# A change to a kernel

A Trainium2 kernel in raw Bass. Each change is traced through the code before it is run; then its result is given, and at the end why.

## The inputs

The reference program's inputs, by name, type and shape:

~~~text
x: float32 [16, 128, 512]
ctx_2048: float32 [16, 128, 512]
g_xattn: float32 [1]
g_ffn: float32 [1]
L0_xattn_wq: float32 [512, 512]
L0_xattn_bq: float32 [512]
L0_xattn_wkv: float32 [1024, 512]
L0_xattn_bkv: float32 [1024]
L0_xattn_wp: float32 [512, 512]
L0_xattn_bp: float32 [512]
L0_ffn_gate_w: float32 [2048, 512]
L0_ffn_up_w: float32 [2048, 512]
L0_ffn_down_w: float32 [512, 2048]
~~~

## The kernel

This version passes the check below. Parts that the changes do not touch are left out, as marked.

~~~python
from contextlib import ExitStack
import concourse.bass as bass
from concourse import mybir
ALU = mybir.AluOpType
ACT = mybir.ActivationFunctionType
AX = mybir.AxisListType
F32 = mybir.dt.float32
F16 = mybir.dt.float16
BF16 = mybir.dt.bfloat16
U32 = mybir.dt.uint32
I32 = mybir.dt.int32
RMAX = bass.bass_isa.ReduceOp.max
P = 128
D = 512
KB = D // P
TILES = 16
# ... lines 17 to 21 left out
UNITS = INNER // P
CHUNKS = INNER // D
QB = 32
NB = D // QB
# ... lines 26 to 30 left out
FP8_MAX = 448.0
FP8_LEAST = 2.0 ** -6
ROUND_FP8 = 1.5 * 2.0 ** 20
# ... lines 34 to 41 left out
def ge(eng, sem, value):
    if not isinstance(value, int) or value > 0:
        eng.wait_ge(sem, value)
def at(ap, i):
    return ap[:, i] if isinstance(i, int) else ap[:, bass.ds(i, 1)].rearrange("p a n -> p (a n)")
def build(nc, x, ctxT, w_units, wq, wp, wkvT, bqT, bkT, bv, bp, gates, out):
    x1_dram = nc.dram_tensor("x1_scratch", [TILES, P, D], F32, kind="Internal").ap()
    with ExitStack() as top:
        def sb(name, shape, dt, ctx=top):
            return ctx.enter_context(nc.sbuf_tensor(name, shape, dt))
        def sem(name, ctx=top):
            return ctx.enter_context(nc.semaphore(name))
        w_parts = sb("w_parts", [P, 3, UNITS, 2 * D], F16)
# ... lines 55 to 57 left out
        w_norm = sb("w_norm", [P, 3], F32)
# ... lines 59 to 61 left out
        bn2 = sb("bn2", [P, TILES, 6], F32)
        with ExitStack() as attn:
# ... lines 64 to 73 left out
            mean1 = sb("mean1", [P, TILES, 2], F32, attn)
            rstd1 = sb("rstd1", [P, TILES], F32, attn)
# ... lines 76 to 78 left out
def rstd_steps(dve, link, var, eps_var, guess, t, rstd):
    link(dve.tensor_scalar(eps_var, var, LN_EPS, None, ALU.add))
    link(dve.tensor_scalar(guess.bitcast(I32), eps_var.bitcast(I32), 1, None, ALU.arith_shift_right))
    link(dve.tensor_scalar(rstd.bitcast(I32), guess.bitcast(I32), -1.0, RSQRT_GUESS, ALU.mult, ALU.add))
    for _ in range(4):
        link(dve.tensor_tensor(t, rstd, rstd, ALU.mult))
        link(dve.tensor_tensor(t, t, eps_var, ALU.mult))
        link(dve.tensor_scalar(t, t, -0.5, 1.5, ALU.mult, ALU.add))
        link(dve.tensor_tensor(rstd, rstd, t, ALU.mult))
def prepare(nc, r):
    x, w_units, wq, wp, wkvT = r["x"], r["w_units"], r["wq"], r["wp"], r["wkvT"]
    ident, ident16 = r["ident"], r["ident16"]
    identh, wqT, wpT, wkv = r["identh"], r["wqT"], r["wpT"], r["wkv"]
    with ExitStack() as ctx:
        def sb(name, shape, dt):
            return ctx.enter_context(nc.sbuf_tensor(name, shape, dt))
        def sem(name):
            return ctx.enter_context(nc.semaphore(name))
        XS = 4
        raw = sb("w_raw", [P, 2, KB, D], F32)
        rawq = sb("w_rawq", [P, 2, KB, D], BF16)
        xin = sb("x_in", [P, XS, D], F32)
# ... lines 101 to 107 left out
        sw = sb("w_scale", [P, 2 * KB], F32)
# ... lines 109 to 113 left out
        bnst = sb("bnst", [P, TILES, 6], F32)
        nt = [sb(f"newton{k}", [P, TILES], F32) for k in range(3)]
# ... lines 116 to 119 left out
        q_in, p_in, kv_in, small_in = sem("q_in"), sem("p_in"), sem("kv_in"), sem("small_in")
        x_in = [sem(f"x_in{k}") for k in range(XS)]
        f_in = [sem(f"f_in{k}") for k in range(2)]
        f_used, x_used = sem("f_used"), sem("x_used")
        consts, ident_set = sem("consts"), sem("ident_set")
        wq_rounded, w_turned, w_stored = sem("wq_rounded"), sem("w_turned"), sem("w_stored")
        step = sem("prepare_step")
        tanh_done, squared, sqrt_done, reduced, summed = sem("tanh_done"), sem("squared"), sem("sqrt_done"), sem("reduced"), sem("summed")
        diag_set, spread = sem("diag_set"), sem("spread")
        block = ctx.enter_context(nc.Block())
        @block.sync
        def _(sp):
            sp.dma_start(raw[:, 0], wq.rearrange("(b p) k -> p b k", p=P)).then_inc(q_in, 16)
            for dst, src in ((r["bq_sb"], r["bqT"]), (r["bk_sb"], r["bkT"]), (r["bv_sb"], r["bv"]),
                             (r["bpb"], r["bp"]), (g_in, r["gates"])):
                sp.dma_start(dst[:], src).then_inc(small_in, 16)
            sp.dma_start(raw[:, 1], wp.rearrange("(b p) k -> p b k", p=P)).then_inc(p_in, 16)
            for t in range(TILES):
                if t >= XS:
                    sp.wait_ge(x_used, t - XS + 1)
                sp.dma_start(xin[:, t % XS], x[t]).then_inc(x_in[t % XS], 16)
# ... lines 141 to 153 left out
        def _(act):
            act.dma_start(wkv[:], wkvT.rearrange("(b p) n -> p b n", p=P)).then_inc(kv_in, 16)
            def load_squares(n):
                if n >= 2:
                    act.wait_ge(f_used, n - 1)
                src = w_units[4 * (n % 4):4 * (n % 4) + 4, :, n // 4, :]
                act.dma_start(squares[:, n % 2], src.rearrange("i p n -> p i n")).then_inc(f_in[n % 2], 16)
# ... lines 161 to 164 left out
            for n in range(8):
                act.wait_ge(w_turned, n + 1)
                nc.scalar.activation((wqT, wpT)[n // 4][:, n % 4], pT[:, n % 2, 0:D], ACT.Copy).then_inc(w_stored, 1)
# ... lines 168 to 179 left out
        def _(pe):
            pe.wait_ge(consts, 4)
            for n in range(8):
# ... lines 183 to 187 left out
                for row in range(KB):
                    last = nc.tensor.transpose(pT[:, n % 2, row * P:(row + 1) * P],
                                               rawq[:, m, row, b * P:(b + 1) * P], ident16[:])
                last.then_inc(w_turned, 1)
# ... lines 192 to 196 left out
        def _(dve):
            done = [0]
            def link(ins):
                done[0] += 1
                ins.then_inc(step, 1)
                dve.wait_ge(step, done[0])
            for m, came in ((0, q_in), (1, p_in)):
                dve.wait_ge(came, 16)
                s = slice(KB * m, KB * m + KB)
                link(dve.tensor_reduce(amax[:, s], raw[:, m], AX.X, ALU.max, apply_absolute_value=True))
                link(dve.tensor_scalar(sw[:, s], amax[:, s], 1.0 / 127.0, 1e-8, ALU.mult, ALU.max))
                link(dve.reciprocal(rsw[:, s], sw[:, s]))
# ... lines 209 to 212 left out
                link(dve.tensor_scalar(raw[:, m], raw[:, m], -127.0, ROUND_INT, ALU.max, ALU.add))
                dve.tensor_scalar(rawq[:, m], raw[:, m], ROUND_INT, None, ALU.subtract).then_inc(wq_rounded, 1)
# ... lines 215 to 219 left out
            dve.tensor_reduce(r["mask"][:], ident[:].rearrange("p (j d) -> p j d", d=DH), AX.X, ALU.add)
# ... lines 221 to 225 left out
            for t in range(TILES):
                dve.wait_ge(x_in[t % XS], 16 * (t // XS + 1))
                dve.bn_stats(bnst[:, t], xin[:, t % XS]).then_inc(x_used, 1)
            dve.wait_ge(x_used, TILES)
            for t in range(TILES):
# ... lines 231 to 237 left out
            link(dve.tensor_scalar(pow3[:].bitcast(U32), inv3[:].bitcast(U32), EXPONENT, None, ALU.bitwise_and))
            link(dve.reciprocal(inv3[:], pow3[:]))
            link(dve.tensor_scalar(r["w_norm"][:], inv3[:], W_SCALE, None, ALU.mult))
# ... lines 241 to 246 left out
def attention(nc, r):
    x, ctxT, w_units, x1_dram = r["x"], r["ctxT"], r["w_units"], r["x1_dram"]
    ident, ident16, identh, mask = r["ident"], r["ident16"], r["identh"], r["mask"]
    wqT, wpT, wkv, w_parts, w_norm = r["wqT"], r["wpT"], r["wkv"], r["w_parts"], r["w_norm"]
    mean1, rstd1, bn2 = r["mean1"], r["rstd1"], r["bn2"]
    with ExitStack() as ctx:
        def sb(name, shape, dt):
            return ctx.enter_context(nc.sbuf_tensor(name, shape, dt))
        def ps(name, shape, dt):
            return ctx.enter_context(nc.psum_tensor(name, shape, dt))
        def sem(name):
            return ctx.enter_context(nc.semaphore(name))
        xa = sb("xa", [P, D], F32)
        xr = sb("xr", [P, D], F32)
        cT = sb("cT", [P, KB, P], F32)
        xn = sb("xn", [P, D], F32)
# ... lines 263 to 266 left out
        q_tok = sb("q_tok", [P, D], F32)
        k_tok = sb("k_tok", [P, D], F32)
# ... lines 269 to 282 left out
        bst = sb("bst", [P, 6], F32)
        wr = sb("wr", [P, 3, D], F32)
        wm = sb("wm", [P, 3, D], F32)
        wh = sb("wh", [P, 3, 2, D], F16)
        wb = sb("wb", [P, 3, 4, NB], F32)
        pT16 = ps("pT16", [P, 2 * D], BF16)
        pW = ps("pW", [P, 2, D], F16)
        pA = ps("pA", [P, D], F32)
        pTr = ps("pTr", [P, D], F32)
# ... lines 292 to 308 stand in the diff
                ge(sp, S["xn_made"], i)
                sp.dma_start(xa[:], row(x, i)).then_inc(S["x_in"], 16)
# ... lines 311 to 363 stand in the diff
                pe.wait_ge(S["exp_made"], n + 1)
                ge(pe, S["p_out"], n)
                for j in range(HG):
                    last = nc.tensor.transpose(pP[:, j * P:(j + 1) * P], pr[:, g % 2, j], ident[:])
                last.then_inc(S["p_turned"], 1)
            def values(i, g):
                n = GROUPS * i + g
                pe.wait_ge(S["p_out"], n + 1)
                if g == 0:
                    pe.wait_ge(S["v_made"], i + 1)
                if g % 2 == 0:
                    ge(pe, S["o_made"], 2 * i + g // 2)
                for j in range(HG):
                    h, c = HG * g + j, (HG * g + j) % HALF * VW
                    last = nc.tensor.matmul(pO[:, c:c + VW], prT[:, g % 2, j], v[:, h], start=True, stop=True)
# ... lines 379 to 385 stand in the diff
            def mul_q(i):
                pe.wait_ge(S["xqT_made"], i + 1)
                pe.wait_ge(S["k_rows"], i + 1)
                for b in range(KB):
                    last = nc.tensor.matmul(pA[:], xqT[:, b], wqT[:, b], start=b == 0, stop=b == KB - 1)
                last.then_inc(S["q_mul"], 1)
            def mul_k(i, b):
                if b == 0:
                    pe.wait_ge(S["c_in"], 16 * (i + 1))
                    ge(pe, S["v_made"], i)
                    ge(pe, S["y_made"], i - 1)
                last = nc.tensor.matmul(pA[:], cT[:, b], wkv[:, b, 0:D], start=b == 0, stop=b == KB - 1)
                if b == KB - 1:
                    last.then_inc(S["k_mul"], 1)
            def mul_v(i, b):
                if b == 0:
                    pe.wait_ge(S["q_rows"], i + 1)
# ... lines 403 to 469 stand in the diff
                                                bias=mx[:, 1, h:h + 1], scale=SM_SCALE)
                last.then_inc(S["exp_made"], 1)
# ... lines 472 to 481 stand in the diff
                ge(act, S["q_mul"], i)
                nc.scalar.activation(xqT[:], pT16[:, 0:D], ACT.Copy).then_inc(S["xqT_made"], 1)
            def q_out(i):
                act.wait_ge(S["q_mul"], i + 1)
                ge(act, S["q_turned"], i)
                nc.scalar.activation(q_tok[:], pA[:], ACT.Copy, scale=sx[:]).then_inc(S["q_rows"], 1)
            def k_out(i):
                act.wait_ge(S["k_mul"], i + 1)
                ge(act, S["k_turned"], i)
                nc.scalar.activation(k_tok[:], pA[:], ACT.Copy).then_inc(S["k_rows"], 1)
            def q_cols(i):
                act.wait_ge(S["q_turned"], i + 1)
                ge(act, S["scored"], GROUPS * i)
                for b in range(KB):
                    last = nc.scalar.activation(qT[:, b], pTr[:, b * P:(b + 1) * P], ACT.Identity,
                                                bias=r["bq_sb"][:, b:b + 1], scale=r["sq"][:, b:b + 1])
                last.then_inc(S["q_cols"], 1)
            def k_cols(i):
                act.wait_ge(S["k_turned"], i + 1)
                ge(act, S["kd_made"], i)
                for b in range(KB):
                    last = nc.scalar.activation(k_feat[:, b], pTr[:, b * P:(b + 1) * P], ACT.Identity,
# ... lines 504 to 555 stand in the diff
                nc.gpsimd.tensor_tensor(kd[:, :, 0], k_feat[:], mask[:, 0:1].unsqueeze(2).to_broadcast([P, KB, P]), ALU.mult)
                for j in range(1, HG):
                    last = nc.gpsimd.tensor_scalar(kd[:, :, j], k_feat[:], mask[:, j:j + 1], 0.0, ALU.mult, ALU.add)
                last.then_inc(S["kd_made"], 1)
            def biased(i):
                pool.wait_ge(S["xr_in"], 16 * (i + 1))
                nc.gpsimd.tensor_tensor(xr[:], xr[:], r["bpb"][:], ALU.add).then_inc(S["xb_made"], 1)
# ... lines 563 to 591 stand in the diff
                h = slice(HG * g, HG * g + HG)
                dve.wait_ge(S["stat_made"], GROUPS * i + g + 1)
                dve.tensor_scalar(mx[:, 1, h], mx[:, 0, h], -SM_SCALE, None, ALU.mult).then_inc(S["max_made"], 1)
            def normed(i):
                dve.wait_ge(S["x_in"], 16 * (i + 1))
                ge(dve, S["xq_made"], i)
                m, s = at(mean1[:].rearrange("p t c -> p (t c)").rearrange("p (t c) -> p t c", c=2), i), at(rstd1[:].unsqueeze(2), i)
                dve.tensor_scalar(xn[:], xa[:], m[:, 0:1], s, ALU.subtract, ALU.mult).then_inc(S["xn_made"], 1)
            def quantise(i, k, src, amax, scale, recip, dst, count, first, scale_free, dst_free, made):
                sem0, val0 = first
                dve.wait_ge(*((sem0, val0) if k == 0 else (count, 5 * i + k)))
                if k == 0:
                    ins = dve.tensor_reduce(amax, src, AX.X, ALU.max, apply_absolute_value=True)
                elif k == 1:
                    ge(dve, *scale_free)
                    ins = dve.tensor_scalar(scale, amax, 1.0 / 127.0, 1e-8, ALU.mult, ALU.max)
                elif k == 2:
                    ins = dve.reciprocal(recip, scale)
                elif k == 3:
                    ins = dve.tensor_scalar(src, src, recip, 127.0, ALU.mult, ALU.min)
                elif k == 4:
                    ins = dve.tensor_scalar(src, src, -127.0, ROUND_INT, ALU.max, ALU.add)
                else:
                    ge(dve, *dst_free)
                    dve.tensor_scalar(dst, src, ROUND_INT, None, ALU.subtract).then_inc(made, 1)
                    return
                ins.then_inc(count, 1)
            def x_step(i, k):
                quantise(i, k, xn[:], ax[:, 0:1], sx[:], ax[:, 1:2], xq[:], S["ax_made"], (S["xn_made"], i + 1),
                         (S["q_rows"], i), (S["xq_turned"], i), S["xq_made"])
            def o_quant(i, k):
                quantise(i, k, o[:], ao[:, 0:1], so[:], ao[:, 1:2], oq[:], S["o_step"], (S["o_made"], 2 * i + 2),
                         (S["y_made"], i), (S["o_turned"], i), S["oq_made"])
            def v_full(i):
                dve.wait_ge(S["v_mul"], i + 1)
                ge(dve, S["pv_made"], GROUPS * i)
                if isinstance(i, int):
                    dve.wait_ge(S["v_ones"], 1)
                heads = lambda ap: ap.rearrange("p (h d) -> p h d", d=DH)
# ... lines 631 to 659 stand in the diff
                ge(dve, S["o_made"], 2 * i + s)
                dve.reciprocal(rz[:], ov[:, :, DH]).then_inc(S["rz_made"], 1)
                dve.wait_ge(S["rz_made"], 2 * i + s + 1)
                ge(dve, S["oq_made"], i)
                dst = o[:, s * HALF * DH:(s + 1) * HALF * DH].rearrange("p (h d) -> p h d", d=DH)
                dve.tensor_tensor(dst, ov[:, :, 0:DH], rz[:].unsqueeze(2).to_broadcast([P, HALF, DH]),
                                  ALU.mult).then_inc(S["o_made"], 1)
            def finish(i, k):
                if k == 0:
                    dve.wait_ge(S["o_mul"], i + 1)
                    ge(dve, S["x1_out"], 16 * i)
                    ge(dve, S["bn_made"], 2 * i)
                    dve.scalar_tensor_tensor(out=y[:], in0=pA[:], scalar=so[:], in1=r["spb"][:], op0=ALU.mult,
                                             op1=ALU.mult).then_inc(S["y_made"], 1)
                elif k == 1:
                    dve.wait_ge(S["y_made"], i + 1)
                    dve.wait_ge(S["xb_made"], i + 1)
                    dve.tensor_tensor(y[:], y[:], xr[:], ALU.add).then_inc(S["x1_made"], 1)
                elif k == 2:
                    dve.wait_ge(S["x1_made"], i + 1)
                    dve.bn_stats(bst[:], y[:]).then_inc(S["bn_made"], 1)
# ... lines 681 to 708 stand in the diff
    with ExitStack() as ctx:
        def sb(name, shape, dt):
            return ctx.enter_context(nc.sbuf_tensor(name, shape, dt))
        def ps(name, shape, dt):
            return ctx.enter_context(nc.psum_tensor(name, shape, dt))
        def sem(name):
            return ctx.enter_context(nc.semaphore(name))
        x1 = sb("x1", [P, TILES, D], F32)
        stats2 = sb("stats2", [P, TILES, 2], F32)
        rstd2 = sb("rstd2", [P, TILES], F32)
        nt = [sb(f"newton2{k}", [P, TILES], F32) for k in range(3)]
# ... lines 720 to 736 left out
        names = """newton x_norm x_scale x_divided x_round x_scaled x_turned xT_hi_made xT_lo_made
            gated tanh_made up_made h1 h_scale h_divided h_round h_scaled h_turned hT_hi_made hT_lo_made down_made
            out_made"""
        S = {n: sem("f_" + n) for n in names.split()}
        x1_in = [sem(f"f_x1_in{t}") for t in range(4)]
        out_done = [sem(f"f_out{t}") for t in range(2)]
        STEPS = TILES * CHUNKS
# ... lines 744 to 746 left out
        def _(sp):
            for t in range(TILES):
                sp.dma_start(x1[:, t], x1_dram[t]).then_inc(x1_in[t // 4], 16)
            def store(t, slot):
                sp.wait_ge(S["out_made"], t + 1)
                dst = out[t] if isinstance(t, int) else out[bass.ds(t, 1)].rearrange("a p n -> (a p) n")
                sp.dma_start(dst, ob[:, slot]).then_inc(out_done[slot], 16)
            with sp.Fori(0, TILES // 2) as j:
                store(j * 2, 0)
                store(j * 2 + 1, 1)
            for slot in range(2):
                sp.wait_ge(out_done[slot], 16 * TILES // 2)
        def run(eng, step, before):
# ... lines 760 to 762 left out
            with eng.Fori(1, TILES // 2 - 1) as j:
                for c in range(2, PAIR + 2):
                    step(j * PAIR + c, j * 2 + c // CHUNKS, c % CHUNKS, c // CHUNKS % 2, False)
            for c in range(2, PAIR + 2):
                step(STEPS - PAIR + c, TILES - 2 + c // CHUNKS, c % CHUNKS, c // CHUNKS % 2, c >= CHUNKS)
        @block.tensor
        def _(pe):
            def turn_x(t, slot):
                pe.wait_ge(S["x_scaled"], t + 1)
                ge(pe, S["xT_hi_made"], t)
                ge(pe, S["xT_lo_made"], t)
                for b in range(KB):
                    last = nc.tensor.transpose(pX[:, b * P:(b + 1) * P], xb[:, b * P:(b + 1) * P], ident[:])
                last.then_inc(S["x_turned"], 1)
            def gate_up(n, t, c, slot):
# ... lines 778 to 780 left out
                ge(pe, S["h1"], 2 * n - 2)
                ge(pe, S["tanh_made"], n - 1)
                for m, bank in ((0, pG), (1, pU)):
                    parts = [(a, b, w) for b in range(KB) for a, w in ((xT_hi, 0), (xT_hi, 1), (xT_lo, 0))]
                    for k, (a, b, w) in enumerate(parts):
                        rhs = w_parts[:, m, 4 * c:4 * c + 4, w * D + b * P:w * D + (b + 1) * P]
# ... lines 787 to 795 left out
            def down(n, t, c):
# ... lines 797 to 801 left out
                for k, (a, b, w) in enumerate(parts):
                    rhs = w_parts[:, 2, 4 * c:4 * c + 4, w * D + b * P:w * D + (b + 1) * P]
# ... lines 804 to 806 left out
            def step(n, t, c, slot, last_tile):
                inside = not isinstance(n, int) or n < STEPS
                lagged = not isinstance(n, int) or n >= 2
# ... lines 810 to 817 left out
                if c == 2 and inside and not last_tile:
                    turn_x(t + 1, 1 - slot)
            run(pe, step, lambda: turn_x(0, 0))
        @block.scalar
        def _(act):
            def x_high(t, slot):
                act.wait_ge(S["x_turned"], t + 1)
                ge(act, S["up_made"], 4 * (t - 1))
                nc.scalar.activation(xT_hi[:, slot], pX[:], ACT.Copy).then_inc(S["xT_hi_made"], 1)
            def tanh(n, c):
                act.wait_ge(S["gated"], n + 1)
                ge(act, S["h1"], 2 * n - 3)
                nc.scalar.activation(th[:, c % 2], pG[:, c % 2], ACT.Tanh, scale=r["th_scale"][:]).then_inc(S["tanh_made"], 1)
            def h_high(n, c):
                act.wait_ge(S["h_turned"], n + 1)
                ge(act, S["down_made"], n - 1)
                nc.scalar.activation(hT_hi[:, c % 2], pH[:, c % 2], ACT.Copy).then_inc(S["hT_hi_made"], 1)
            def step(n, t, c, slot, last_tile):
                inside = not isinstance(n, int) or n < STEPS
                if not isinstance(n, int) or n >= 2:
# ... lines 838 to 844 left out
        def _(pool):
            def blocks(ap):
                return ap.rearrange("p (b k) -> p b k", k=QB)
            def x_divide(t):
                pool.wait_ge(S["x_scale"], 4 * t + 3)
                nc.gpsimd.tensor_tensor(blocks(xb[:]), blocks(xb[:]), xs[:, 2].unsqueeze(2).to_broadcast([P, NB, QB]),
                                        ALU.mult).then_inc(S["x_divided"], 1)
            def x_multiply(t):
                pool.wait_ge(S["x_round"], 4 * t + 4)
                nc.gpsimd.tensor_tensor(blocks(xb[:]), blocks(xb[:]), xs[:, 3].unsqueeze(2).to_broadcast([P, NB, QB]),
                                        ALU.mult).then_inc(S["x_scaled"], 1)
            def h_divide(n, c):
                pool.wait_ge(S["h_scale"], 4 * n + 3)
                v = blocks(h[:, c % 2])
                nc.gpsimd.tensor_tensor(v, v, hs[:, c % 2, 2].unsqueeze(2).to_broadcast([P, NB, QB]),
                                        ALU.mult).then_inc(S["h_divided"], 1)
            def h_multiply(n, c):
                pool.wait_ge(S["h_round"], 4 * n + 4)
                v = blocks(h[:, c % 2])
                nc.gpsimd.tensor_tensor(v, v, hs[:, c % 2, 3].unsqueeze(2).to_broadcast([P, NB, QB]),
                                        ALU.mult).then_inc(S["h_scaled"], 1)
            def step(n, t, c, slot, last_tile):
                if isinstance(n, int) and n >= STEPS:
# ... lines 868 to 879 left out
        def _(dve):
            done = [0]
            def link(ins):
                done[0] += 1
                ins.then_inc(S["newton"], 1)
                dve.wait_ge(S["newton"], done[0])
            def x_norm(t):
                if isinstance(t, int):
                    dve.wait_ge(x1_in[t // 4], 16 * 4)
                ge(dve, S["x_turned"], t)
                m, s = at(stats2[:], t), at(rstd2[:].unsqueeze(2), t)
                dve.tensor_scalar(xb[:], at(x1, t), m[:, 0:1], s, ALU.subtract, ALU.mult).then_inc(S["x_norm"], 1)
            def scales(src, s, k, count, n, eps, factor):
                if k == 0:
                    ins = dve.tensor_reduce(s[:, 0], src.rearrange("p (b k) -> p b k", k=QB), AX.X, ALU.max,
                                            apply_absolute_value=True)
                elif k == 1:
                    dve.wait_ge(count, 4 * n + 1)
                    ins = dve.tensor_scalar(s[:, 1], s[:, 0], 1.0 / FP8_MAX, eps, ALU.mult, ALU.max)
                elif k == 2:
                    dve.wait_ge(count, 4 * n + 2)
                    ins = dve.reciprocal(s[:, 2], s[:, 1])
# ... lines 902 to 904 left out
            def rounds(v, m, k, count, n, divided):
                if k == 0:
                    dve.wait_ge(divided, n + 1)
                    ge(dve, count, 4 * n)
                    ins = dve.tensor_scalar(m.bitcast(U32), v.bitcast(U32), EXPONENT, None, ALU.bitwise_and)
                elif k == 1:
                    dve.wait_ge(count, 4 * n + 1)
                    ins = dve.tensor_scalar(m, m, FP8_LEAST, ROUND_FP8, ALU.max, ALU.mult)
                elif k == 2:
                    dve.wait_ge(count, 4 * n + 2)
                    ins = dve.tensor_tensor(v, v, m, ALU.add)
                else:
                    dve.wait_ge(count, 4 * n + 3)
                    ins = dve.tensor_tensor(v, v, m, ALU.subtract)
# ... lines 919 to 926 left out
            def x_low(t, slot):
                dve.wait_ge(S["xT_hi_made"], t + 1)
                dve.tensor_tensor(xT_lo[:, slot].rearrange("p b t -> p (b t)"), pX[:],
                                  xT_hi[:, slot].rearrange("p b t -> p (b t)"), ALU.subtract).then_inc(S["xT_lo_made"], 1)
            def gating(n, c, k):
                if k == 0:
                    dve.wait_ge(S["tanh_made"], n + 1)
                    ge(dve, S["h_turned"], n - 1)
                    dve.scalar_tensor_tensor(out=h[:, c % 2], in0=th[:, c % 2], scalar=1.0, in1=pG[:, c % 2],
                                             op0=ALU.add, op1=ALU.mult).then_inc(S["h1"], 1)
                else:
                    dve.wait_ge(S["up_made"], n + 1)
                    dve.wait_ge(S["h1"], 2 * n + 1)
                    dve.tensor_tensor(h[:, c % 2], h[:, c % 2], pU[:, c % 2], ALU.mult).then_inc(S["h1"], 1)
            def h_scales(n, c, k):
                if k == 0:
                    dve.wait_ge(S["h1"], 2 * n + 2)
# ... lines 944 to 947 left out
            def h_low(n, c):
                dve.wait_ge(S["hT_hi_made"], n + 1)
                dve.tensor_tensor(hT_lo[:, c % 2].rearrange("p b t -> p (b t)"), pH[:, c % 2],
                                  hT_hi[:, c % 2].rearrange("p b t -> p (b t)"), ALU.subtract).then_inc(S["hT_lo_made"], 1)
            def result(t, n, slot):
                dve.wait_ge(S["down_made"], n + 1)
                ge(dve, out_done[slot], 8 * (t - slot))
                dve.scalar_tensor_tensor(out=ob[:, slot], in0=pD[:], scalar=r["out_scale"][:], in1=at(x1, t),
                                         op0=ALU.mult, op1=ALU.add).then_inc(S["out_made"], 1)
            def step(n, t, c, slot, last_tile):
                inside = not isinstance(n, int) or n < STEPS
                nxt = inside and not last_tile
                if not isinstance(n, int) or n >= 2:
# ... lines 961 to 978 left out
                if c == 1 and (not isinstance(n, int) or n >= CHUNKS):
                    result(t - 1, n - 2, 1 - slot)
            def before():
                for t in range(TILES):
# ... lines 983 to 994 left out
def kernel(**inputs):
# ... lines 996 to 1005 left out
    arrays = {
        "x": _np.ascontiguousarray(a["x"]),
        "ctxT": _np.ascontiguousarray(a["ctx_2048"].transpose(0, 2, 1)),
        "w_units": _np.ascontiguousarray(_np.stack([gate, up, down], axis=2)),
# ... lines 1010 to 1027 left out
~~~

## The check

Each version is built for the chip and then run in the instruction-level simulator with its race detector on. The run must end, and the outputs must be finite and agree with the reference within bounds. A version can fail by a data race, a semaphore race, a deadlock, NaN or inf, wrong values, a read of memory that it has not written, or a refusal by the build. The simulator fills memory that was never written with NaN and refuses most reads of bytes that still belong to an earlier tile.

## Change 1, to the kernel above

~~~diff
--- before.py
+++ after.py
@@ -292,17 +292,35 @@
         pS = ps("pS", [P, 2, D], F32)
         pP = ps("pP", [P, D], F32)
         pO = ps("pO", [P, D], F32)
-        names = """x_in xr_in c_in w_in0 w_in1 w_in2 x1_out
+        names = """x_in xr_in c_in x1_out
             xn_made ax_made xq_made xq_turned xqT_made q_mul q_rows q_turned q_cols
             k_mul k_rows k_turned k_cols kd_made v_mul v_made v_cleared v_ones
             scored stat_made max_made exp_made p_turned p_out pv_made o_made o_step oq_made o_turned oqT_made
             o_mul y_made xb_made x1_made rz_made bn_made
-            w_max w_step w_divided w_exp w_added w_rounded w_scaled w_hi_made w_lo_made w_turned w_out"""
+            """
+        w_names = "w_in w_max w_step w_divided w_exp w_added w_rounded w_scaled w_hi_made w_lo_made w_turned w_out"
         S = {n: sem("a_" + n) for n in names.split()}
-        w_in = [S["w_in0"], S["w_in1"], S["w_in2"]]
+        SW = [{n: sem(f"a_{n}{u}") for n in w_names.split()} for u in range(3)]
         block = ctx.enter_context(nc.Block())
         def row(t, i):
             return t[i] if isinstance(i, int) else t[bass.ds(i, 1)].rearrange("a p n -> (a p) n")
+        LAG = 2
+        def turns(eng, plan, steps):
+            def turn(i):
+                for token in plan.split():
+                    name = token.rstrip("'")
+                    tile = i - (len(token) - len(name))
+                    if not isinstance(i, int) or 0 <= tile < TILES:
+                        if name[-1].isdigit():
+                            steps[name[:-1]](tile, int(name[-1]))
+                        else:
+                            steps[name](tile)
+            for i in range(LAG + 1):
+                turn(i)
+            with eng.Fori(LAG + 1, TILES) as i:
+                turn(i)
+            for i in range(TILES, TILES + LAG):
+                turn(i)
         @block.sync
         def _(sp):
             def load_x(i):
@@ -311,53 +329,30 @@
             def load_c(i):
                 ge(sp, S["v_mul"], i)
                 sp.dma_start(cT[:], row(ctxT, i).rearrange("(b p) m -> p b m", p=P)).then_inc(S["c_in"], 16)
-            def load_w(i):
-                for u in range(3):
-                    ge(sp, S["w_hi_made"], 3 * i - 2 + u)
-                    ge(sp, S["w_lo_made"], 3 * i - 2 + u)
-                    src = w_units[i, :, u] if isinstance(i, int) else w_units[bass.ds(i, 1), :, u].rearrange("a p n -> (a p) n")
-                    sp.dma_start(wr[:, u], src).then_inc(w_in[u], 16)
+            def load_w(i, u):
+                ge(sp, SW[u]["w_hi_made"], i)
+                ge(sp, SW[u]["w_lo_made"], i)
+                src = w_units[i, :, u] if isinstance(i, int) else w_units[bass.ds(i, 1), :, u].rearrange("a p n -> (a p) n")
+                sp.dma_start(wr[:, u], src).then_inc(SW[u]["w_in"], 16)
+            def load_xr(i):
+                ge(sp, S["x1_made"], i)
+                sp.dma_start(xr[:], row(x, i)).then_inc(S["xr_in"], 16)
             def store(i):
                 sp.wait_ge(S["x1_made"], i + 1)
                 sp.dma_start(row(x1_dram, i), y[:]).then_inc(S["x1_out"], 16)
-            def load_xr(i):
-                ge(sp, S["x1_made"], i)
-                sp.dma_start(xr[:], row(x, i)).then_inc(S["xr_in"], 16)
-            load_x(0)
-            load_c(0)
-            load_w(0)
-            load_xr(0)
-            for i in (0, 1):
-                load_x(i + 1)
-                load_w(i + 1)
-                load_c(i + 1)
-            with sp.Fori(2, TILES - 1) as i:
-                store(i - 2)
-                load_xr(i - 1)
-                load_x(i + 1)
-                load_w(i + 1)
-                load_c(i + 1)
-            for i in range(TILES - 1, TILES + 2):
-                store(i - 2)
-                if i - 1 < TILES:
-                    load_xr(i - 1)
+            steps = {"c": load_c, "x": load_x, "w": load_w, "r": load_xr, "s": store}
+            turns(sp, "c x r' w0 s'' w1 w2", steps)
             sp.wait_ge(S["x1_out"], 16 * TILES)
-        def turns(eng, turn):
-            for i in range(3):
-                turn(i, True, i >= 1, i >= 2)
-            with eng.Fori(3, TILES) as i:
-                turn(i, True, True, True)
-            turn(TILES, False, True, True)
-            turn(TILES + 1, False, False, True)
         @block.tensor
         def _(pe):
+            def next_tile(i):
+                return min(i + 2, TILES) if isinstance(i, int) else i + 2
             def scores(i, g):
                 n = GROUPS * i + g
                 if g == 0:
                     pe.wait_ge(S["q_cols"], i + 1)
                     pe.wait_ge(S["kd_made"], i + 1)
-                if g >= 2:
-                    pe.wait_ge(S["exp_made"], n - 1)
+                ge(pe, S["exp_made"], n - 1)
                 nc.tensor.matmul(pS[:, g % 2], qT[:, g], kd[:, g], start=True, stop=True).then_inc(S["scored"], 1)
             def turn_p(i, g):
                 n = GROUPS * i + g
@@ -379,7 +374,8 @@
                 last.then_inc(S["pv_made"], 1)
             def turn_x(i):
                 pe.wait_ge(S["xq_made"], i + 1)
-                ge(pe, S["oqT_made"], i - 2)
+                ge(pe, S["xqT_made"], i)
+                ge(pe, S["oqT_made"], i - 1)
                 for b in range(KB):
                     last = nc.tensor.transpose(pT16[:, b * P:(b + 1) * P], xq[:, b * P:(b + 1) * P], ident16[:])
                 last.then_inc(S["xq_turned"], 1)
@@ -403,67 +399,50 @@
                 last = nc.tensor.matmul(pA[:], cT[:, b], wkv[:, b, D:2 * D], start=b == 0, stop=b == KB - 1)
                 if b == KB - 1:
                     last.then_inc(S["v_mul"], 1)
-            def turn_rows(i, which):
-                if which == 0:
-                    pe.wait_ge(S["q_rows"], i + 1)
-                    pe.wait_ge(S["k_cols"], i + 1)
-                else:
-                    pe.wait_ge(S["k_rows"], i + 1)
-                    ge(pe, S["q_cols"], i)
-                src = k_tok if which else q_tok
+            def turn_rows(src, made):
                 for b in range(KB):
                     last = nc.tensor.transpose(pTr[:, b * P:(b + 1) * P], src[:, b * P:(b + 1) * P], ident[:])
-                last.then_inc(S["k_turned" if which else "q_turned"], 1)
+                last.then_inc(made, 1)
+            def turn_k(i):
+                pe.wait_ge(S["k_rows"], i + 1)
+                ge(pe, S["q_cols"], i)
+                turn_rows(k_tok, S["k_turned"])
+            def turn_q(i):
+                pe.wait_ge(S["q_rows"], i + 1)
+                pe.wait_ge(S["k_cols"], i + 1)
+                turn_rows(q_tok, S["q_turned"])
             def turn_w(i, u):
-                pe.wait_ge(S["w_lo_made"], 3 * i + u + 1)
-                ge(pe, S["w_out"], 3 * i + u)
+                pe.wait_ge(SW[u]["w_lo_made"], i + 1)
+                if u:
+                    pe.wait_ge(SW[u - 1]["w_out"], i + 1)
+                else:
+                    ge(pe, SW[2]["w_out"], i)
                 for part in range(2):
                     for b in range(KB):
                         last = nc.tensor.transpose(pW[:, part, b * P:(b + 1) * P], wh[:, u, part, b * P:(b + 1) * P], identh[:])
-                last.then_inc(S["w_turned"], 1)
+                last.then_inc(SW[u]["w_turned"], 1)
             def turn_o(i):
                 pe.wait_ge(S["oq_made"], i + 1)
-                if isinstance(i, int) and i + 1 >= TILES:
-                    pe.wait_ge(S["xqT_made"], TILES)
-                else:
-                    pe.wait_ge(S["xqT_made"], i + 2)
+                pe.wait_ge(S["xqT_made"], next_tile(i))
                 for b in range(KB):
                     last = nc.tensor.transpose(pT16[:, b * P:(b + 1) * P], oq[:, b * P:(b + 1) * P], ident16[:])
                 last.then_inc(S["o_turned"], 1)
             def mul_o(i):
                 pe.wait_ge(S["oqT_made"], i + 1)
-                pe.wait_ge(S["v_made"], TILES if isinstance(i, int) and i + 2 > TILES else i + 2)
+                pe.wait_ge(S["v_made"], next_tile(i))
                 for b in range(KB):
                     last = nc.tensor.matmul(pA[:], oqT[:, b], wpT[:, b], start=b == 0, stop=b == KB - 1)
                 last.then_inc(S["o_mul"], 1)
-            def turn(i, new, old, done):
-                b = i - 1
-                plan = """S0 S1 K0 K1 P0 S2 K2 K3 P1 V0 S3 tx V1 mq P2 tk W0 V2 P3 v0 v1 V3 tq W1 v2 v3 to W2 mo"""
-                for name in plan.split():
-                    k, d = name[:-1], name[-1]
-                    if name in ("to", "mo"):
-                        if old:
-                            (turn_o if name == "to" else mul_o)(b)
-                    elif k in ("S", "P", "V"):
-                        if old:
-                            {"S": scores, "P": turn_p, "V": values}[k](b, int(d))
-                    elif new:
-                        if name == "tx":
-                            turn_x(i)
-                        elif name == "mq":
-                            mul_q(i)
-                        elif name in ("tk", "tq"):
-                            turn_rows(i, name == "tk")
-                        else:
-                            {"K": mul_k, "v": mul_v, "W": turn_w}[k](i, int(d))
-            turns(pe, turn)
+            steps = {"S": scores, "P": turn_p, "V": values, "xt": turn_x, "q": mul_q, "k": mul_k, "v": mul_v,
+                     "kt": turn_k, "qt": turn_q, "W": turn_w, "ot": turn_o, "o": mul_o}
+            turns(pe, """P2' W0' P3' V2' V3' W1' k0 k1 k2 k3 xt kt q W2' v0 v1 v2 v3 qt ot' S0 S1 o' S2 P0 S3 P1 V0
+                V1""", steps)
         @block.scalar
         def _(act):
             def exps(i, g):
                 n = GROUPS * i + g
                 act.wait_ge(S["max_made"], n + 1)
-                if g >= 2:
-                    act.wait_ge(S["p_turned"], n - 1)
+                ge(act, S["p_turned"], n - 1)
                 for j in range(HG):
                     h = HG * g + j
                     last = nc.scalar.activation(pr[:, g % 2, j], pS[:, g % 2, j * P:(j + 1) * P], ACT.Exp,
@@ -472,10 +451,7 @@
             def p_copy(i, g):
                 n = GROUPS * i + g
                 act.wait_ge(S["p_turned"], n + 1)
-                if g >= 2:
-                    act.wait_ge(S["pv_made"], n - 1)
-                elif not isinstance(i, int) or i > 0:
-                    act.wait_ge(S["pv_made"], n - 1)
+                ge(act, S["pv_made"], n - 1)
                 nc.scalar.activation(prT[:, g % 2], pP[:], ACT.Copy).then_inc(S["p_out"], 1)
             def xq_out(i):
                 act.wait_ge(S["xq_turned"], i + 1)
@@ -504,52 +480,37 @@
                                                 bias=r["bk_sb"][:, b:b + 1])
                 last.then_inc(S["k_cols"], 1)
             def w_high(i, u):
-                act.wait_ge(S["w_scaled"], 3 * i + u + 1)
-                ge(act, S["w_turned"], 3 * i - 2 + u)
-                nc.scalar.activation(wh[:, u, 0], wr[:, u], ACT.Copy).then_inc(S["w_hi_made"], 1)
+                act.wait_ge(SW[u]["w_scaled"], i + 1)
+                ge(act, SW[u]["w_turned"], i)
+                nc.scalar.activation(wh[:, u, 0], wr[:, u], ACT.Copy).then_inc(SW[u]["w_hi_made"], 1)
             def w_copy(i, u):
-                act.wait_ge(S["w_turned"], 3 * i + u + 1)
-                nc.scalar.activation(at(w_parts[:, u], i), pW[:].rearrange("p a n -> p (a n)"), ACT.Copy).then_inc(S["w_out"], 1)
+                act.wait_ge(SW[u]["w_turned"], i + 1)
+                nc.scalar.activation(at(w_parts[:, u], i), pW[:].rearrange("p a n -> p (a n)"), ACT.Copy).then_inc(SW[u]["w_out"], 1)
             def oq_out(i):
                 act.wait_ge(S["o_turned"], i + 1)
                 ge(act, S["o_mul"], i)
                 nc.scalar.activation(oqT[:], pT16[:, 0:D], ACT.Copy).then_inc(S["oqT_made"], 1)
-            def turn(i, new, old, done):
-                b = i - 1
-                plan = "E0 E1 C0 E2 ko C1 E3 xo qo C2 kc h0 C3 h1 c0 qc c1 h2 oo c2"
-                for name in plan.split():
-                    k, d = name[0], name[1]
-                    if k in "EC":
-                        if old:
-                            (exps if k == "E" else p_copy)(b, int(d))
-                    elif name == "oo":
-                        if old:
-                            oq_out(b)
-                    elif new:
-                        if k in "hc":
-                            (w_high if k == "h" else w_copy)(i, int(d))
-                        else:
-                            {"ko": k_out, "xo": xq_out, "qo": q_out, "kc": k_cols, "qc": q_cols}[name](i)
-            turns(act, turn)
+            steps = {"E": exps, "P": p_copy, "k": k_out, "x": xq_out, "q": q_out, "kc": k_cols, "qc": q_cols,
+                     "H": w_high, "W": w_copy, "o": oq_out}
+            turns(act, """P3' W0' H2' W1' k x q kc W2' qc o' E0 E1 H0 E2 H1 E3""", steps)
         @block.gpsimd
         def _(pool):
             def blocks(ap):
                 return ap.rearrange("p (b k) -> p b k", k=QB)
             def w_divide(i, u):
-                pool.wait_ge(S["w_step"], 9 * i + 3 * u + 2)
+                pool.wait_ge(SW[u]["w_step"], 3 * i + 2)
                 s = wb[:, u, 2].unsqueeze(2).to_broadcast([P, NB, QB])
-                nc.gpsimd.tensor_tensor(blocks(wr[:, u]), blocks(wr[:, u]), s, ALU.mult).then_inc(S["w_divided"], 1)
+                nc.gpsimd.tensor_tensor(blocks(wr[:, u]), blocks(wr[:, u]), s, ALU.mult).then_inc(SW[u]["w_divided"], 1)
             def w_finish(i, u):
-                n = 3 * i + u + 1
-                pool.wait_ge(S["w_added"], n)
-                nc.gpsimd.tensor_tensor(wr[:, u], wr[:, u], wm[:, u], ALU.subtract).then_inc(S["w_rounded"], 1)
-                pool.wait_ge(S["w_rounded"], n)
+                pool.wait_ge(SW[u]["w_added"], i + 1)
+                nc.gpsimd.tensor_tensor(wr[:, u], wr[:, u], wm[:, u], ALU.subtract).then_inc(SW[u]["w_rounded"], 1)
+                pool.wait_ge(SW[u]["w_rounded"], i + 1)
                 s = wb[:, u, 3].unsqueeze(2).to_broadcast([P, NB, QB])
-                nc.gpsimd.tensor_tensor(blocks(wr[:, u]), blocks(wr[:, u]), s, ALU.mult).then_inc(S["w_scaled"], 1)
+                nc.gpsimd.tensor_tensor(blocks(wr[:, u]), blocks(wr[:, u]), s, ALU.mult).then_inc(SW[u]["w_scaled"], 1)
             def w_low(i, u):
-                pool.wait_ge(S["w_hi_made"], 3 * i + u + 1)
-                ge(pool, S["w_turned"], 3 * i - 2 + u)
-                nc.gpsimd.tensor_tensor(wh[:, u, 1], wr[:, u], wh[:, u, 0], ALU.subtract).then_inc(S["w_lo_made"], 1)
+                pool.wait_ge(SW[u]["w_hi_made"], i + 1)
+                ge(pool, SW[u]["w_turned"], i)
+                nc.gpsimd.tensor_tensor(wh[:, u, 1], wr[:, u], wh[:, u, 0], ALU.subtract).then_inc(SW[u]["w_lo_made"], 1)
             def k_spread(i):
                 pool.wait_ge(S["k_cols"], i + 1)
                 ge(pool, S["scored"], GROUPS * i)
@@ -563,29 +524,15 @@
             nc.gpsimd.memset(v[:], 0.0).then_inc(S["v_cleared"], 1)
             pool.wait_ge(S["v_cleared"], 1)
             nc.gpsimd.memset(v[:, :, DH:DH + 1], 1.0).then_inc(S["v_ones"], 1)
-            def turn(i, new, old, done):
-                if new:
-                    w_divide(i, 0)
-                    w_divide(i, 1)
-                    w_divide(i, 2)
-                    w_finish(i, 0)
-                if old:
-                    biased(i - 1)
-                if new:
-                    w_low(i, 0)
-                    w_finish(i, 1)
-                    k_spread(i)
-                    w_low(i, 1)
-                    w_finish(i, 2)
-                    w_low(i, 2)
-            turns(pool, turn)
+            steps = {"D": w_divide, "F": w_finish, "L": w_low, "k": k_spread, "b": biased}
+            turns(pool, """F2' b' L2' D0 k D1 F0 D2 F1 L0 L1""", steps)
         @block.vector
         def _(dve):
             def maxima(i, g):
                 n = GROUPS * i + g
                 h = slice(HG * g, HG * g + HG)
                 dve.wait_ge(S["scored"], n + 1)
-                ge(dve, S["max_made"], n)
+                ge(dve, S["max_made"], n - 3)
                 dve.tensor_reduce(mx[:, 0, h], pS[:, g % 2].rearrange("p (j m) -> p j m", m=P), AX.X,
                                   ALU.max).then_inc(S["stat_made"], 1)
             def maxima_neg(i, g):
@@ -631,29 +578,28 @@
                 dve.tensor_tensor(v[:, :, 0:DH], heads(pA[:]), heads(r["bv_sb"][:]), ALU.add).then_inc(S["v_made"], 1)
             def w_scale(i, u, k):
                 if k == 0:
-                    dve.wait_ge(w_in[u], 16 * (i + 1))
+                    dve.wait_ge(SW[u]["w_in"], 16 * (i + 1))
                     dve.tensor_reduce(wb[:, u, 0], wr[:, u].rearrange("p (b k) -> p b k", k=QB), AX.X, ALU.max,
-                                      apply_absolute_value=True).then_inc(S["w_max"], 1)
+                                      apply_absolute_value=True).then_inc(SW[u]["w_max"], 1)
                 elif k == 1:
-                    dve.wait_ge(S["w_max"], 3 * i + u + 1)
-                    dve.tensor_scalar(wb[:, u, 1], wb[:, u, 0], 1.0 / FP8_MAX, 1e-30, ALU.mult, ALU.max).then_inc(S["w_step"], 1)
+                    dve.wait_ge(SW[u]["w_max"], i + 1)
+                    dve.tensor_scalar(wb[:, u, 1], wb[:, u, 0], 1.0 / FP8_MAX, 1e-30, ALU.mult, ALU.max).then_inc(SW[u]["w_step"], 1)
                 elif k == 2:
-                    dve.wait_ge(S["w_step"], 9 * i + 3 * u + 1)
-                    dve.reciprocal(wb[:, u, 2], wb[:, u, 1]).then_inc(S["w_step"], 1)
+                    dve.wait_ge(SW[u]["w_step"], 3 * i + 1)
+                    dve.reciprocal(wb[:, u, 2], wb[:, u, 1]).then_inc(SW[u]["w_step"], 1)
                 else:
-                    dve.tensor_scalar(wb[:, u, 3], wb[:, u, 1], w_norm[:, u:u + 1], None, ALU.mult).then_inc(S["w_step"], 1)
+                    dve.tensor_scalar(wb[:, u, 3], wb[:, u, 1], w_norm[:, u:u + 1], None, ALU.mult).then_inc(SW[u]["w_step"], 1)
             def w_round(i, u, k):
-                n = 6 * i + 2 * u
                 if k == 0:
-                    dve.wait_ge(S["w_divided"], 3 * i + u + 1)
+                    dve.wait_ge(SW[u]["w_divided"], i + 1)
                     dve.tensor_scalar(wm[:, u].bitcast(U32), wr[:, u].bitcast(U32), EXPONENT, None,
-                                      ALU.bitwise_and).then_inc(S["w_exp"], 1)
+                                      ALU.bitwise_and).then_inc(SW[u]["w_exp"], 1)
                 elif k == 1:
-                    dve.wait_ge(S["w_exp"], n + 1)
-                    dve.tensor_scalar(wm[:, u], wm[:, u], FP8_LEAST, ROUND_FP8, ALU.max, ALU.mult).then_inc(S["w_exp"], 1)
+                    dve.wait_ge(SW[u]["w_exp"], 2 * i + 1)
+                    dve.tensor_scalar(wm[:, u], wm[:, u], FP8_LEAST, ROUND_FP8, ALU.max, ALU.mult).then_inc(SW[u]["w_exp"], 1)
                 else:
-                    dve.wait_ge(S["w_exp"], n + 2)
-                    dve.tensor_tensor(wr[:, u], wr[:, u], wm[:, u], ALU.add).then_inc(S["w_added"], 1)
+                    dve.wait_ge(SW[u]["w_exp"], 2 * i + 2)
+                    dve.tensor_tensor(wr[:, u], wr[:, u], wm[:, u], ALU.add).then_inc(SW[u]["w_added"], 1)
             def o_half(i, s):
                 ov = pO[:, 0:HALF * VW].rearrange("p (h c) -> p h c", c=VW)
                 dve.wait_ge(S["pv_made"], GROUPS * i + 2 * s + 2)
@@ -681,28 +627,13 @@
                 else:
                     dve.wait_ge(S["bn_made"], 2 * i + 1)
                     dve.tensor_scalar(at(bn2[:], i), bst[:], 1.0, None, ALU.mult).then_inc(S["bn_made"], 1)
-            plan = """m0 n0 f0 a0 f1 m1 a1 f2 n1 a2 f3 a3 x0 b0 x1 b1 x2 b2 x3 b3 x4 c0 x5 c1 x6 c2 m2 c3 n2
-                A0 A1 A2 m3 B0 n3 B1 h0 B2 C0 C1 h1 C2 o0 o1 o2 o3 o4 o5 v0"""
-            def turn(i, new, old, done):
-                b = i - 1
-                for name in plan.split():
-                    k, d = name[0], int(name[1])
-                    if k in "mnho":
-                        if old:
-                            {"m": maxima, "n": maxima_neg, "h": o_half, "o": o_quant}[k](b, d)
-                    elif k == "f":
-                        if done:
-                            finish(i - 2, d)
-                    elif new:
-                        if k == "x":
-                            x_step(i, d - 1) if d else normed(i)
-                        elif k == "v":
-                            v_full(i)
-                        elif k in "abc":
-                            w_scale(i, "abc".index(k), d)
-                        else:
-                            w_round(i, "ABC".index(k), d)
-            turns(dve, turn)
+            steps = {"m": maxima, "n": maxima_neg, "xn": normed, "x": x_step, "o": o_quant, "v": v_full, "y": finish,
+                     "h": o_half}
+            for u, (scale, rounding) in enumerate(("aA", "bB", "cC")):
+                steps[scale] = lambda i, k, u=u: w_scale(i, u, k)
+                steps[rounding] = lambda i, k, u=u: w_round(i, u, k)
+            turns(dve, """h0' C2' y2'' y3'' h1' xn x0 x1 x2 x3 x4 x5 a0 b0 a1 b1 a2 b2 a3 b3 o0' A0 o1' A1 o2' A2
+                o3' o4' v o5' c0 B0 c1 B1 c2 m0 n0 m1 n1 B2 c3 m2 C0 n2 y0' C1 m3 n3 y1'""", steps)
 def feed_forward(nc, r):
     x1_dram, out = r["x1_dram"], r["out"]
     w_parts, ident, bn2 = r["w_parts"], r["ident"], r["bn2"]
~~~

### Trace

1. The diff, hunk by hunk.
- Names: the shared `w_*` semaphores become three sets `SW[u]`. A new `turns(eng, plan, steps)` reads plan tokens. A prime means one tile back. Turns run 0..2, then `Fori(3, 16)`, then 16 and 17.
- Sync: `load_w` goes per unit (wr, `w_in`), and the plan is `c x r' w0 s'' w1 w2`.
- PE: `scores` waits through `ge` on `exp_made`. `turn_x` waits on `xqT_made` and on `oqT_made` at i-1. `turn_rows` is split into `turn_k` and `turn_q` (pTr). `turn_w` (pW) uses `SW`. `next_tile` serves pT16 and pA. A new plan.
- ACT: the `exps` and `p_copy` waits go through `ge`. w_high and w_copy use `SW`. A new plan.
- Pool: w_divide, w_finish and w_low use `SW`. A new plan.
- DVE: `maxima` waits for `max_made` at n-3. w_scale and w_round use `SW`. A new plan.

2. Token parsing. `name = token.rstrip("'")`, and a trailing digit selects `steps[name[:-1]](tile, digit)`. `xt`, `kt`, `qt`, `ot`, `kc`, `qc` and `xn` end in letters and are keys. `y2''` gives `finish(i-2, 2)`. At turn 0 the guard `0 <= tile < TILES` drops primed tokens. In the loop i starts at 3, so i-2 is at least 1. The lambdas bind `u=u`. Every token resolves.

3. Per-unit counts. DVE increments `SW[u]["w_step"]` three times per tile, at k=1, 2 and 3. The reciprocal waits for 3i+1 and the pool for 3i+2. `w_exp` rises twice per tile, with waits at 2i+1 and 2i+2. `w_added`, `w_scaled`, `w_hi_made` and `w_lo_made` rise once, with waits at i+1. `w_finish` multiplies by wb[:, u, 3], which k=3 writes. In the DVE plan a3 precedes A2, b3 precedes B2 and c3 precedes C2. `w_added` therefore follows that write in issue order, and VectorE is a strict FIFO. No wait names the third `w_step`. Several instructions with waits lie between a3 and A2: A0 waits on `w_divided`, and A1 and A2 wait on `w_exp`. c3 is followed by m2 and C0, then C1 and C2. This stays a small doubt, and the old code carried a wait of the same shape.

4. pW. `turn_w(i, 0)` waits for `SW[2]["w_out"]` at i, and u=1 and 2 wait for the previous unit's `w_out` at i+1. PE plays W0' W1' W2' and ACT plays W0' W1' W2'. One buffer, filled and emptied in turn: it is ordered.

5. pA over one turn. `mul_k(i)` waits for `v_made` i and `y_made` i-1. `q` waits for `k_rows` i+1, and `v0` for `q_rows` i+1. `mul_o(i-1)` waits for `v_made` at next_tile(i-1) = i+1. The next k, at tile i+1, waits for `y_made` at i, which is finish(i-1, 0). Each overwrite waits for its reader. On the drain, next_tile(15) = min(17, 16) = 16, a count that is reached.

6. pT16 and pTr. `xt(i)` waits for `oqT_made` i-1, covering tile i-2, whose `ot` ran in turn i-1. `ot(i-1)` waits for `xqT_made` i+1. `kt` waits for `q_cols` i, and `qt` for `k_cols` i+1. Both are ordered.

7. Does `max_made` at n-3 still protect mx? `maxima(i, g)` overwrites the columns read by `maxima_neg` at n-4, which made `max_made` n-3. The count fits. The second half of mx is rewritten only after scored n+1. That needs `exp_made` n-1, which covers the exponent of tile i-1 on the same columns. Closed.

8. Softmax chain: who serves each step? PE plays S0..S3, P0 P1 V0 V1, then P2' P3' V2' V3' a turn later. DVE plays m0..m3 and n0..n3. ACT plays E0 E1 E2 E3 and, from its whole plan `P3' W0' H2' W1' k x q kc W2' qc o' E0 E1 H0 E2 H1 E3`, only `P3'` of `p_copy`. The removed ACT plan held C0, C1, C2 and C3. The question is whether anything else increments `p_out`. In the printed code only `p_copy` does: `nc.scalar.activation(prT[:, g % 2], pP[:], ACT.Copy).then_inc(S["p_out"], 1)`. No DVE step has that role, and no pool step does either; pool could not read PSUM.

9. Turn 0 by hand, up to that place. ACT: k after `k_mul` 1, x after `xq_turned` 1, q after `q_mul` 1, kc, then qc after `q_turned` 1. Pool: D0 after `w_step` 2, k after `k_cols` 1, D1. DVE: xn, x0..x5, the a and b scales, A0..A2 after D0, v after `v_mul` 1, then B0 after D1, B1, c2, m0. PE S0 needs `q_cols` 1 and `kd_made` 1, which exist. S0 and S1 run (`exp_made` thresholds -1 and 0). m0 n0 m1 n1 follow, then E0 and E1. H0 waits for F0, which follows A2. S2 needs `exp_made` 1, P0 needs `exp_made` 1 and `p_out` 0, and S3 needs `exp_made` 2. All pass, and `p_turned` reaches 1.

10. Next on PE is P1, tile 0, g=1, n=1: `pe.wait_ge(S["exp_made"], n + 1)` is met at 2. Then `ge(pe, S["p_out"], n)` asks for `p_out` >= 1. ACT after E1 has H0, then E2 (`max_made` 3 and `p_turned` 1, met), H1 after F1, and E3, n=3. E3 asks `ge(act, S["p_turned"], n - 1)`, so `p_turned` >= 2, which only P1 can give. ACT stops at E3 and never reaches P3' of turn 1. Even there, `p_copy(0, 3)` would ask `p_turned` >= 4. PE waits for ACT and ACT waits for PE, on every schedule.

11. The other engines. DVE passes m3 and n3 (`scored` 4 exists), enters turn 1 and stops at h0', which asks `pv_made` 2 while V0 has not run. Sync stops at r', x or a later wait without affecting the cycle. In turn 0 no unordered access shows: E reads the pS bank after n, and S2 and S3 overwrite after `exp_made` 1 and 2. `turn_p` P0 writes pP with no prior user. The left-out lines define allocation, GROUPS and prologue, and the plan's four groups fix GROUPS at 4.

12. Weighing. The missing P0, P1 and P2 copies on ACT block tile 0 on every schedule, before any store. The third `w_step` write of step 3 is at most a possible race. Forecast: the run will hang in turn 0, PE on `p_out` >= 1 and ACT on `p_turned` >= 2.

Verdict before the run: it deadlocks (chance of passing: 2 in 100).

### Result

The version deadlocked.

~~~text
DeadlockException: Deadlock detected!
simulate(): machine quiescent with 25 timeline(s) still parked — deadlock:
  core 0 I-1113: parked on SemWait { wait: SyncWait { sync_type: semaphore, id: 151, ant_name: Some("a_p_turned"), wait_mode: sem_ge_imm, wait_value: Some(2), wait_reg: None }, receive_overhead_ns: 8 }
  core 0 I-1404: parked on SemWait { wait: SyncWait { sync_type: semaphore, id: 194, ant_name: Some("a_w_added2"), wait_mode: sem_ge_imm, wait_value: Some(1), wait_reg: None }, receive_overhead_ns: 35 }
  core 0 I-1608: parked on SemWait { wait: SyncWait { sync_type: semaphore, id: 153, ant_name: Some("a_pv_made"), wait_mode: sem_ge_imm, wait_value: Some(2), wait_reg: None }, receive_overhead_ns: 7 }
[cut]
~~~

## Trying a fix

Steps 8 and 10 found it: `a_p_turned` at 2 is ACT's E3, `a_pv_made` at 2 is DVE's h0', and `a_w_added2` at 1 is Pool's F2' behind it. The ACT plan must supply P0 and P1 before E3, and P2' before P3'. The printed message is cut.

~~~diff
--- before.py
+++ after.py
@@ -493,5 +493,5 @@
             steps = {"E": exps, "P": p_copy, "k": k_out, "x": xq_out, "q": q_out, "kc": k_cols, "qc": q_cols,
                      "H": w_high, "W": w_copy, "o": oq_out}
-            turns(act, """P3' W0' H2' W1' k x q kc W2' qc o' E0 E1 H0 E2 H1 E3""", steps)
+            turns(act, """P2' P3' W0' H2' W1' k x q kc W2' qc o' E0 E1 H0 P0 E2 H1 P1 E3""", steps)
         @block.gpsimd
         def _(pool):
~~~

P0 on ACT lets PE's P1 run, whose `p_turned` 2 serves both ACT's P1 and E3. V0 and V1 then release h0', and P2' and P3' follow PE's order in the next turn. The other plans hold every digit they need. The waits in `p_copy` already guard pP and prT. The remaining risk is a race in later turns that the hang hid. Chance of passing: 88 in 100.

The patched version passed the check.

The passing run confirms that the three added copies end the hang; the patch cures it on that one line and takes back nothing of the change. The patched version was not run on a chip. The cause asks too much with "P0 and P1 before E3": E3's `ge(act, S["p_turned"], n - 1)` needs PE's P1, which of the copies waits for ACT's P0 alone. ACT's P1 could also follow E3.

## Why change 1 failed

The rule comes from the code: a wait ends only when its count is reached, so an in-order engine cannot supply a count from behind a wait that depends on it. The removed ACT plan kept this by `E0 E1 C0 E2 ko C1 E3 xo qo C2 kc h0 C3`: every group had its `p_copy`, and C0 stood ahead of E3. A chip would hang too, since in the failing version the only increments of `p_out` stand behind E3, whose wait needs PE's P1.

The trace in hindsight. Steps 8 and 10 decided it, and both hold: step 8 found that only `P3'` of `p_copy` is called, and step 10 counted the two waits that close the cycle. Step 11 placed DVE at h0', which the message bears out.

The doubt of step 3, that no wait of the same tile names the third `w_step`, falls away: `w_added` is raised by a later VectorE compute instruction, so the pool's wait on it covers that write. The patched version keeps that wait shape and the simulator accepted it, which decides nothing about a chip. Step 11 took GROUPS = 4 from the plan, as its definition is left out; the printed waits fit it.

To carry over. When per-engine schedules are rewritten as plan strings, list for each semaphore the tokens that increment it and check that every group and tile occurs once. Then walk the first turns until every primed token has run, asking whether each wait's producer stands ahead of any wait that depends on it.
